# A change to a kernel

A Trainium2 kernel in raw Bass. Each change is traced through the code before it is run; then its result is given, and at the end why.

## The inputs

The reference program's inputs, by name, type and shape:

~~~text
x: float32 [2, 256, 512]
ctx_4096: float32 [2, 512, 512]
L0_attn_norm_w: float32 [512]
L0_attn_in_proj_w: float32 [18560, 512]
L0_attn_conv_w: float32 [10240, 4]
L0_attn_conv_b: float32 [10240]
L0_attn_dt_bias: float32 [128]
L0_attn_A_log: float32 [128]
L0_attn_Dp: float32 [128]
L0_attn_gnorm_w: float32 [8192]
L0_attn_out_proj_w: float32 [512, 8192]
L0_xattn_x1_scale: float32 [1]
L0_xattn_x1_zp: float32 [1]
L0_xattn_x2_scale: float32 [1]
L0_xattn_x2_zp: float32 [1]
L0_ffn_up: float32 [16, 32, 128]
L0_ffn_down: float32 [16, 128, 32]
L0_ffn_perm: int32 [512]
~~~

## The kernel

This version passes the check below. Parts that the changes do not touch are left out, as marked.

~~~python
from contextlib import ExitStack
import concourse.bass as bass
from concourse import mybir
F32 = mybir.dt.float32
F32R = mybir.dt.float32r
BF16 = mybir.dt.bfloat16
I32 = mybir.dt.int32
ALU = mybir.AluOpType
ACT = mybir.ActivationFunctionType
P = 128
BATCH, SEQ, D = 2, 256, 512
TOK = BATCH * SEQ
TT = TOK // P
DK = D // P
GROUPS, HEADS, HD = 8, 128, 64
GH = HEADS // GROUPS
INNER = HEADS * HD
GC = INNER // GROUPS
CT = GC // P
STEPS = GROUPS * CT
TAPS = 4
PAR = TAPS + 1
NIN = 2 + 2 * CT
NCONV = 2 + CT
LEAD = 1
LEAD_CONV = 2
EARLY = 6
EPS = 1e-5
W_RING, RAW_RING = 6, 6
WO_RING, RAWO_RING = 4, 2
E_RING = 4
MASKED = -1e30
CTX = 512
FH, FD, FM = 16, 32, 128
WARM = 16
WARM_A, WARM_B = 18, 20
MAGIC = 1.5 * 2.0 ** 23
B_STEP, C_STEP = 4, 6
FIRST_STEPS = 4
FIRST_LOADED, FIRST_CAST = 14, 13
def wait(eng, sem, value):
    if isinstance(value, int) and value <= 0:
        return
    eng.wait_ge(sem, value)
def is_first(n):
    return isinstance(n, int) and n == 0
def is_last(n):
    return isinstance(n, int) and n == GROUPS - 1
def extra_of(n, t):
    if is_last(n):
        return None
    return {B_STEP: ("B", t), C_STEP: ("C", t)}.get(t)
def before(n):
    return n - 1
def step_tiles(n, t):
    if t == CT:
        return [(n, ("g", CT - 1))]
    extra = extra_of(n, t)
    back = (0, ("C0", 0)) if is_first(n) and t == 0 else (n, ("g", t - 1)) if t else (n - 1, ("g", CT - 1))
    return [(n, ("h", t))] + ([(n, extra)] if extra else []) + [back]
def following(n, t):
    if is_last(n):
        return step_tiles(n, t + 1) if t < CT else []
    return step_tiles(n, t + 1) if t + 1 < CT else step_tiles(n + 1, 0)
def prepared_at(n, t):
    return following(n, t)[-1:] if is_first(n) and t == FIRST_STEPS else following(n, t)
def after_following(n, t):
    if is_last(n):
        return step_tiles(n, t + 2) if t + 2 <= CT else []
    return step_tiles(n, t + 2) if t + 2 < CT else step_tiles(n + 1, t + 2 - CT)
def body_tiles(n):
    return [tile for t in range(CT) for _, tile in step_tiles(n, t)] + ([("g", CT)] if is_last(n) else [])
def first_stream():
    return [("B0", 0)] + body_tiles(0)
def place(n, tile):
    if tile == ("g", CT - 1):
        return (n, NIN - 2) if is_last(n) else (n + 1, 1)
    return n, body_tiles(n).index(tile)
def ring_index(n, tile):
    return 0 if tile[0] == "B0" else LEAD + place(n, tile)[1]
def tile_index(n, tile):
    return 0 if tile[0] == "B0" else NIN * place(n, tile)[0] + ring_index(n, tile)
def conv_order(n, tile):
    if tile[0] == "B0":
        return 0
    order = [x for x in body_tiles(n) if x[0] != "g"].index(tile)
    return order + (1 if is_first(n) else LEAD_CONV)
def conv_index(n, tile):
    return NCONV * n + conv_order(n, tile)
def param_slot(tile):
    return {"B": 0, "C": 1, "B0": 0, "C0": 1}.get(tile[0], 2 + tile[1])
def lagged(n, t, lag):
    return (n, t - lag) if t >= lag else (n - 1, t - lag + CT)
def decoder_layer(nc, x, ctx_in, w_in, w_dt, w_out, conv_first, conv_par, norm_w, dt_bias, a_log, d_skip,
                  gnorm, quant, up, down, perm, perm_by_part, out):
    acs_dram = nc.dram_tensor("acs_rows", [HEADS, 3, BATCH, P], F32, kind="Internal").ap()
    with ExitStack() as ctx:
        def sb(name, shape, dt=F32):
            return ctx.enter_context(nc.sbuf_tensor(name, shape, dt))
        def psum(name, shape):
            return ctx.enter_context(nc.psum_tensor(name, shape, F32))
        def sem(name):
            return ctx.enter_context(nc.semaphore(name))
# ... lines 104 to 110 left out
        wo_hi = sb("wo_hi", [P, WO_RING, D], F32R)
        wo_lo = sb("wo_lo", [P, WO_RING, D], F32R)
        hid = sb("hid", [P, 4, TOK])
        gate = sb("gate", [P, 4, TOK])
        bc = sb("bc", [P, 2, TOK])
        th = sb("th", [P, 2, TOK])
        gth = sb("gth", [P, TOK])
        hdt = sb("hdt", [P, 2, TT, P])
        gm = sb("gm", [P, 3, BATCH, P])
        e = sb("e", [P, E_RING, 2, 3, BATCH, P])
        z = sb("z", [P, 2, TOK])
        z_hi = sb("z_hi", [P, 4, TOK], F32R)
        z_lo = sb("z_lo", [P, 4, TOK], F32R)
        sq = sb("sq", [P, TOK])
        sqsum = sb("sqsum", [P, TOK])
        ident_b = sb("ident_b", [P, P], BF16)
        ident = sb("ident", [P, P])
        ones = sb("ones", [P, 1])
        conv0 = sb("conv0", [P, 2 * PAR])
# ... lines 130 to 163 left out
        negrow = sb("negrow", [1, P])
        q2 = sb("q2", [P, BATCH * DK, D], BF16)
        ps_in = psum("ps_in", [P, 2, 512])
        ps_o = psum("ps_o", [P, TT, 512])
        ps_y = psum("ps_y", [P, 512])
        ps_t = psum("ps_t", [P, 512])
        s_x = [sem(f"x_loaded{t}") for t in range(TT)]
# ... lines 171 to 173 left out
        s_rawo = [sem(f"rawo_loaded{i}") for i in range(RAWO_RING)]
        s_rows = [sem(f"rows_loaded{i}") for i in range(E_RING)]
        s_ctx = [sem(f"context_loaded{i}") for i in range(2)]
        s_hi = sem("w_hi_done")
# ... lines 178 to 183 left out
        s_taps = sem("taps_done")
        s_cth = sem("conv_tanh_done")
        s_conv = sem("conv_done")
        s_gth = sem("gate_tanh_done")
        s_gate = sem("gate_done")
        s_t = sem("turn_ready")
        s_tf = sem("turn_free")
        s_sc = sem("scores_ready")
        s_gm = sem("scores_masked")
        s_msk = sem("rows_masked")
        s_exp = sem("exp_done")
        s_ma = sem("decay_diagonal_ready")
        s_mb = sem("decay_off_ready")
        s_y = sem("y_ready")
        s_z1 = sem("y_free")
        s_z = sem("z_done")
        s_zhi = sem("z_hi_done")
        s_zlo = sem("z_lo_done")
        s_sq = sem("square_done")
# ... lines 203 to 225 left out
        s_skip = sem("skip_spread")
        s_pa = sem("prologue_scalar")
        s_pp = sem("prologue_gpsimd")
        s_acs = sem("acs_stored")
        s_dtw = sem("dt_weights_split")
        s_perm = sem("perm_loaded")
        s_pk = sem("perm_kept")
        s_iota = sem("numbers_ready")
        s_qd = sem("quant_params")
        s_cs = sem("context_scaled")
        s_cc = sem("context_rounded")
        s_q2 = sem("context_quantised")
        s_ffw = sem("ffn_loaded")
        s_tp = sem("take_put_ready")
        s_uph = sem("up_hi_done")
        s_upl = sem("up_lo_done")
        s_cq = sem("q2_sums_ready")
        s_cr = sem("q2_sums_kept")
        s_ev = sem("variance_ready")
# ... lines 245 to 293 left out
        def out_bank(t):
            return ps_o[:, t, :]
        def feature_bank(k):
            return (ps_in[:, 0, :], ps_in[:, 1, :], ps_y[:, :], ps_t[:, :])[k]
        def up_banks(i):
            return ps_o[:, 2 * (i % 2):2 * (i % 2) + 2, :]
        def w_slot(n, tile):
            return ring_index(n, tile) % W_RING
        def raw_count(n, tile):
            if tile[0] == "B0":
                return 16
            return (NIN // RAW_RING * 16) * place(n, tile)[0] + 16 * (ring_index(n, tile) // RAW_RING + 1)
        def early(n, tile):
            return tile[0] == "B0" or (is_first(place(n, tile)[0]) and ring_index(n, tile) < EARLY)
        def in_bank(n, tile):
            i = ring_index(n, tile)
            if early(n, tile) and i >= 2:
                return ps_o[:, i - 2, :]
            return ps_in[:, i % 2, :]
        def conv_dst(tile):
            if tile[0] == "h":
                return hid[:, tile[1] % 4, :]
            return bc[:, {"B": 0, "C": 1}[tile[0][0]], :]
        def conv_par_of(tile):
            return (conv0, param_slot(tile) * PAR) if tile[0] in ("B0", "C0") else (curc, param_slot(tile) * PAR)
        block = ctx.enter_context(nc.Block())
        @block.sync
        def _(sp):
            def load_in(n, tile):
                j = tile_index(n, tile)
                wait(sp, s_lo, j - RAW_RING + 1)
                sp.dma_start(raw[:, w_slot(n, tile), :], w_in[bass.ds(j, 1), :, :].rearrange("a p c -> (a p) c"))\
                  .then_inc(s_raw[w_slot(n, tile)], 16)
# ... lines 327 to 331 left out
            loads = [(nw[:, :], norm_w), (hcol[:, 0:1], dt_bias), (hcol[:, 1:2], a_log), (conv0[:, :], conv_first),
                     (d2[:, :], d_skip), (gn_in[:, :], gnorm), (convp[:, :, :], conv_par),
                     (qs[:, :], quant.partition_broadcast(P))]
            for dst, src in loads:
                sp.dma_start(dst, src).then_inc(s_par, 16)
            def load_out(m, q):
                wait(sp, s_olo, CT * m + q - RAWO_RING + 1)
                sp.dma_start(rawo[:, q % RAWO_RING, :], w_out[bass.ds(CT * m + q, 1), :, :]
                             .rearrange("a p c -> (a p) c")).then_inc(s_rawo[q % RAWO_RING], 16)
            def load_rows(m, q):
                u = CT * m + q
                wait(sp, s_y, u - E_RING + 1)
                row = acs_dram[bass.ds(2 * u, 2), :, :, :].rearrange("h k b i -> (h k b i)")
                sp.dma_start(e[:, q % E_RING, :, :, :, :].rearrange("p h k b i -> p (h k b i)"),
                             row.partition_broadcast(P)).then_inc(s_rows[q % E_RING], 16)
            def load_context(c):
                wait(sp, s_q2, c - 1)
                sp.dma_start(craw[:, c % 2, :], ctx_in[c // DK, (c % DK) * P:(c % DK + 1) * P, :])\
                  .then_inc(s_ctx[c % 2], 16)
            def store_acs():
                sp.wait_ge(s_dtv, 3)
                for k in range(3):
                    sp.dma_start(acs_dram[:, k, :, :], acs.rearrange("p (b c i) -> p c b i", b=BATCH, c=2)
                                 [:, min(k, 1), :, :]).then_inc(s_acs, 16)
            def step(n, t):
                if t + 1 < CT:
                    load_rows(n, t + 1)
                if t + 1 == CT and not is_last(n):
                    load_rows(n + 1, 0)
                for tile in after_following(n, t):
                    load_in(*tile)
                load_out(*lagged(n, t, 1))
                if is_last(n):
                    load_context(t)
            def load_first(lo, hi):
                for tile in first_stream()[lo:hi]:
                    load_in(0, tile)
# ... lines 369 to 374 left out
            load_first(11, 12)
            sp.wait_ge(s_acs, 16 * 3)
            for q in range(3):
                load_rows(0, q)
# ... lines 379 to 401 left out
        def _(pool):
# ... lines 403 to 406 left out
            pool.wait_ge(s_pp, 3)
            pool.affine_select(out=ident[:, :], in_=ident[:, :], compare_op=ALU.not_equal, fill=1.0, base=0,
                               pattern=[[-1, P]], channel_multiplier=1).then_inc(s_pp, 1)
            pool.affine_select(out=sel[:, :], in_=sel[:, :], compare_op=ALU.is_ge, fill=0.0, base=0,
                               pattern=[[1, P]], channel_multiplier=-HD).then_inc(s_pp, 1)
            pool.wait_ge(s_pp, 5)
            pool.affine_select(out=sel[:, :], in_=sel[:, :], compare_op=ALU.is_ge, fill=0.0, base=HD - 1,
                               pattern=[[-1, P]], channel_multiplier=HD).then_inc(s_pp, 1)
            pool.iota(iota_row[:, :], [[1, D]], base=0, channel_multiplier=0,
                      allow_small_or_imprecise_dtypes=True).then_inc(s_iota, 1)
            pool.iota(dcol[:, :], [[P, DK]], base=0, channel_multiplier=1,
                      allow_small_or_imprecise_dtypes=True).then_inc(s_iota, 1)
            for k, two in enumerate((slice(0, 2), slice(2, 4))):
                pool.wait_ge(s_var, 2 * k + 2)
                pool.tensor_tensor(rstds[:, :, two], rstds[:, :, two], half[:, :, two], ALU.pow).then_inc(s_rst, 1)
            pool.wait_ge(s_pa, 2)
            pool.wait_ge(s_nt, TT)
            pool.tensor_tensor(wo_lo[:, dt_slot, :], wdt_raw, wo_hi[:, dt_slot, :].bitcast(F32),
                               ALU.subtract).then_inc(s_dtw, 1)
            def split(j, slot):
                pool.wait_ge(s_hi, j + 1)
                wait(pool, s_in, j - W_RING + 1)
                pool.tensor_tensor(w_lo[:, slot, :], raw[:, slot, :], w_hi[:, slot, :].bitcast(F32),
                                   ALU.subtract).then_inc(s_lo, 1)
            def split_in(n, tile):
                split(tile_index(n, tile), w_slot(n, tile))
            def split_out(m, q):
                u = CT * m + q
                pool.wait_ge(s_ohi, u + 1)
                wait(pool, s_ou, u - WO_RING + 1)
                pool.tensor_tensor(wo_lo[:, q % WO_RING, :], rawo[:, q % RAWO_RING, :],
                                   wo_hi[:, q % WO_RING, :].bitcast(F32), ALU.subtract).then_inc(s_olo, 1)
            def rows_arrived(m, q):
                pool.wait_ge(s_rows[q % E_RING], 16 * (CT // E_RING * m + q // E_RING + 1))
            def mask_rows(m, q):
                for k in (0, 2):
                    d = e[:, q % E_RING, :, k, :, :]
                    last = pool.affine_select(out=d, in_=d, compare_op=ALU.is_ge, fill=MASKED, base=0,
                                              pattern=[[0, 2], [0, BATCH], [1, P]], channel_multiplier=-1)
                last.then_inc(s_msk, 1)
            def decays_off(m, q):
                u = CT * m + q
                pool.wait_ge(s_exp, 2 * u + 1)
                if q == 0:
                    pool.wait_ge(s_gm, 2 * m + 2)
                o = e[:, q % E_RING, :, 1, :, :].rearrange("p h b i -> p h (b i)")
                pool.tensor_tensor(o, o, gm[:, 1, :, :].rearrange("p b i -> p (b i)").unsqueeze(1)
                                   .broadcast_to([P, 2, BATCH * P]), ALU.mult).then_inc(s_mb, 1)
            def add_square(m, q):
                pool.wait_ge(s_sq, CT * m + q + 1)
                if q > 1:
                    pool.wait_ge(s_sqs, (CT - 1) * m + q - 1)
                pool.tensor_tensor(sqsum[:, :], sqsum[:, :], sq[:, :], ALU.add).then_inc(s_sqs, 1)
            def group_rms(m):
                pool.wait_ge(s_ms, m + 1)
                pool.tensor_tensor(rgrp[:, :], ssum[:, :], half[:, 0, :], ALU.pow).then_inc(s_r, 1)
            def step(n, t):
                tiles = prepared_at(n, t)
                decays_off(*lagged(n, t, 2))
                if t == 3:
                    group_rms(n - 1)
                for tile in tiles[:-1]:
                    split_in(*tile)
                rows_arrived(n, t)
                split_in(*tiles[-1])
                m, q = lagged(n, t, 3)
                if q:
                    add_square(m, q)
                mask_rows(n, t)
                split_out(*lagged(n, t, 2))
            def split_first(lo, hi):
                for tile in first_stream()[lo:hi]:
                    split_in(0, tile)
            def mask_first(q):
                rows_arrived(0, q)
                mask_rows(0, q)
            split_first(0, 7)
            split_out(0, 0)
            split_first(7, 9)
            mask_first(0)
            mask_first(1)
            decays_off(0, 0)
            split_first(9, 10)
            decays_off(0, 1)
            mask_first(2)
            mask_first(3)
            split_first(10, 12)
            split_out(0, 1)
            split_first(12, FIRST_CAST)
            for t in range(FIRST_STEPS, CT):
                step(0, t)
            with pool.Fori(1, GROUPS - 1) as n:
                for t in range(CT):
                    step(n, t)
            for t in range(CT):
# ... lines 502 to 511 left out
            group_rms(last_m)
            for k, tiles in enumerate((slice(0, 2), slice(2, 4), slice(0, 2), slice(2, 4))):
                pool.wait_ge(s_ev, k + 1)
                pool.tensor_tensor(rstd[:, tiles], rstd[:, tiles], half[:, 0, tiles], ALU.pow).then_inc(s_ep, 1)
        @block.scalar
        def _(act):
            def cast(j, slot, loaded):
                act.wait_ge(s_raw[slot], loaded)
                wait(act, s_in, j - W_RING + 1)
                act.activation(w_hi[:, slot, :], raw[:, slot, :], ACT.Copy).then_inc(s_hi, 1)
            def cast_in(n, tile):
                cast(tile_index(n, tile), w_slot(n, tile), raw_count(n, tile))
            def cast_out(m, q):
                act.wait_ge(s_rawo[q % RAWO_RING], (CT // RAWO_RING * 16) * m + 16 * (q // RAWO_RING + 1))
                wait(act, s_ou, CT * m + q - WO_RING + 1)
                act.activation(wo_hi[:, q % WO_RING, :], rawo[:, q % RAWO_RING, :], ACT.Copy).then_inc(s_ohi, 1)
            def tap0(n, tile):
                act.wait_ge(s_in, tile_index(n, tile) + 1)
                if tile == ("h", 0):
                    act.wait_ge(s_curc, n + 1)
                if tile[0] == "h":
                    wait(act, s_z1, CT * n + tile[1] - 3)
                else:
                    act.wait_ge(s_sc, 2 * n + 2)
                at = param_slot(tile) * PAR
                act.activation(conv_dst(tile), in_bank(n, tile), ACT.Identity, scale=curc[:, at + 3:at + 4],
                               bias=curc[:, at + 4:at + 5]).then_inc(s_tap0, 1)
            def tanh_of(c, order, dst):
                act.wait_ge(s_taps, c + 1)
                wait(act, s_conv, c - 1)
                act.activation(th[:, order % 2, :], dst, ACT.Tanh, scale=0.5).then_inc(s_cth, 1)
            def conv_tanh(n, tile):
                tanh_of(conv_index(n, tile), conv_order(n, tile), conv_dst(tile))
            def tap0_first(tile):
                act.wait_ge(s_in, tile_index(0, tile) + 1)
                par, at = conv_par_of(tile)
                act.activation(conv_dst(tile), in_bank(0, tile), ACT.Identity, scale=par[:, at + 3:at + 4],
                               bias=par[:, at + 4:at + 5]).then_inc(s_tap0, 1)
            def gate_tanh(m, q):
                act.wait_ge(s_in, tile_index(m, ("g", q)) + 1)
                wait(act, s_gate, CT * m + q)
                act.activation(gth[:, :], in_bank(m, ("g", q)), ACT.Tanh, scale=0.5).then_inc(s_gth, 1)
            def exps(m, q):
                u = CT * m + q
                act.wait_ge(s_msk, u + 1)
                if q == 0:
                    act.wait_ge(s_curg, 2 * m + 2)
                for late in (0, 1):
                    for hh in range(2):
                        for b in range(BATCH):
                            h = 2 * q + hh
                            a = e[:, q % E_RING, hh, 2, b, :] if late else e[:, q % E_RING, hh, 0:2, b, :]
                            last = act.activation(a, a, ACT.Exp, bias=nag[:, 2 * b + late, h:h + 1])
                    last.then_inc(s_exp, 1)
            def z_high_and_square(m, q):
                u = CT * m + q
                act.wait_ge(s_z, u + 1)
                wait(act, s_ou, u - 3)
                act.activation(z_hi[:, q % 4, :], z[:, q % 2, :], ACT.Copy,
                               scale=curs[:, CT + q:CT + q + 1]).then_inc(s_zhi, 1)
                if q == 0:
                    wait(act, s_ss, m)
                else:
                    wait(act, s_sqs, (CT - 1) * m + q - 1)
                act.activation(sqsum[:, :] if q == 0 else sq[:, :], z[:, q % 2, :], ACT.Square).then_inc(s_sq, 1)
            def context_scale(c):
                act.wait_ge(s_ctx[c % 2], 16 * (c // 2 + 1))
                act.wait_ge(s_qd, 1)
                act.activation(craw[:, c % 2, :], craw[:, c % 2, :], ACT.Relu, scale=qd[:, 1:2], bias=qs[:, 3:4])\
                   .then_inc(s_cs, 1)
            def context_keep(c):
                act.wait_ge(s_cc, c + 1)
                act.activation(q2[:, c, :], craw[:, c % 2, :], ACT.Identity, bias=offset[:, :]).then_inc(s_q2, 1)
            def dt_exp():
                act.wait_ge(s_dtv, 1)
                act.activation(sp_e, sp_a, ACT.Exp, scale=-1.0).then_inc(s_dta, 1)
            def dt_log():
                act.wait_ge(s_dtv, 2)
                act.activation(sp_l, sp_w, ACT.Ln).then_inc(s_dta, 1)
            def dt_inverse():
                act.preload_act_table(ACT.Exp)
                act.wait_ge(s_dta, 2)
                act.activation(sp_r, sp_l, ACT.Exp, scale=-1.0).then_inc(s_dta, 1)
            def step(n, t):
                tiles = prepared_at(n, t)
                extra, earlier = extra_of(n, t), extra_of(n, t - 1)
                gate_tanh(*lagged(n, t, 2))
                for tile in tiles:
                    cast_in(*tile)
                if earlier:
                    conv_tanh(n, earlier)
                cast_out(*lagged(n, t, 2))
                if is_last(n) and t >= 2:
                    context_keep(t - 2)
                if is_last(n) and t >= 1:
                    context_scale(t - 1)
                tap0(n, ("h", t))
                exps(*lagged(n, t, 1))
                conv_tanh(n, ("h", t))
                if extra:
                    tap0(n, extra)
                z_high_and_square(*lagged(n, t, 2))
            def cast_first(lo, hi):
                for tile in first_stream()[lo:hi]:
                    cast_in(0, tile)
# ... lines 617 to 676 left out
            def norm_scale(t):
                act.wait_ge(s_aff, t // 2 + 1)
                act.activation(e1[:, t, :], res[:, t, :], ACT.Relu, scale=qa[:, t:t + 1],
                               bias=qb[:, t:t + 1]).then_inc(s_x1, 1)
# ... lines 681 to 703 left out
        def _(dve):
            chain = [0]
            def step_of(ins):
                chain[0] += 1
                ins.then_inc(s_v, 1)
                dve.wait_ge(s_v, chain[0])
# ... lines 710 to 712 left out
            for k, pair in enumerate(((0, 1), (2, 3))):
# ... lines 714 to 720 left out
                dve.wait_ge(s_v, 4 * k + 4)
                dve.tensor_scalar(rstds[:, 0, two], mv[:, two, 1], EPS, None, ALU.add).then_inc(s_var, 1)
                dve.wait_ge(s_var, 2 * k + 1)
                dve.scalar_tensor_tensor(rstds[:, 1, two], rstds[:, 0, two], EPS, mv[:, two, 1], ALU.mult, ALU.add)\
# ... lines 725 to 740 left out
            def start_residual(k):
                dve.tensor_scalar(res[:, k, :], res[:, k, :], resc[:, 0, k:k + 1], resc[:, 1, k:k + 1],
                                  ALU.mult, ALU.subtract).then_inc(s_res, 1)
            def dt_abs():
                dve.wait_ge(s_dt, 1)
                step_of(dve.tensor_scalar(sp_v, ps_y[:, :], hcol[:, 0:1], None, ALU.add))
                dve.scalar_tensor_tensor(sp_a, sp_v, -1.0, sp_v, ALU.mult, ALU.max).then_inc(s_dtv, 1)
            def dt_w():
                dve.wait_ge(s_dta, 1)
                dve.tensor_scalar(sp_w, sp_e, 1.0, None, ALU.add).then_inc(s_dtv, 1)
                dve.wait_ge(s_dtv, 2)
                step_of(dve.tensor_scalar(sp_a, sp_w, -1.0, None, ALU.add))
                step_of(dve.tensor_tensor(sp_c, sp_e, sp_a, ALU.subtract))
            def dt_sum():
                dve.wait_ge(s_dta, 3)
                step_of(dve.tensor_tensor(sp_c, sp_c, sp_r, ALU.mult))
                step_of(dve.tensor_tensor(sp_c, sp_c, sp_l, ALU.add))
                step_of(dve.scalar_tensor_tensor(dt_h, sp_v, 0.0, sp_c, ALU.max, ALU.add))
                step_of(dve.tensor_scalar(r1, dt_h, hcol[:, 2:3], -1.0, ALU.mult, ALU.mult))
            def dt_scan():
                for b in range(BATCH):
                    seq = slice(b * SEQ, (b + 1) * SEQ)
                    last = dve.tensor_tensor_scan(acs[:, seq], one_row[:, seq], r1[:, seq], 0.0, ALU.mult, ALU.add)
                last.then_inc(s_dtv, 1)
            def dt_keep():
                dve.wait_ge(s_dtt, 1)
                dve.tensor_scalar(naT[:, :, :], ps_t[:, :].rearrange("p (c h) -> p c h", c=TT), -1.0, None,
                                  ALU.mult).then_inc(s_dtT, 1)
                dve.wait_ge(s_dtt, 2)
                dve.tensor_scalar(dtT[:, :, :], ps_y[:, :].rearrange("p (c h) -> p c h", c=TT), 0.5, None,
                                  ALU.mult).then_inc(s_dtT, 1)
                dve.wait_ge(s_dtT, 2)
            def skip_params():
                dve.wait_ge(s_skip, 1)
                step_of(dve.tensor_scalar(skipgn[:, :, 0:CT], ps_t[:, 0:GROUPS * CT]
                                          .rearrange("p (g t) -> p g t", g=GROUPS), 0.5, None, ALU.mult))
# ... lines 777 to 792 left out
            def context_round(c):
                dve.wait_ge(s_cs, c + 1)
                dve.tensor_scalar(craw[:, c % 2, :], craw[:, c % 2, :], 255.0, MAGIC, ALU.min, ALU.add)\
                   .then_inc(s_cc, 1)
            def one_hot(k):
                if k == 0:
                    dve.wait_ge(s_iota, 2)
                    dve.wait_ge(s_pk, 2)
                    dve.wait_ge(s_in, LEAD + NIN * GROUPS - 1)
                dve.tensor_scalar(take[:, k, :], perm_row[:, :], dcol[:, k:k + 1], None, ALU.is_equal)\
                   .then_inc(s_tp, 1)
                dve.tensor_scalar(put[:, k, :], iota_row[:, :], perm_col[:, k:k + 1], None, ALU.is_equal)\
                   .then_inc(s_tp, 1)
            def taps_of(c, dst, bank, par, at):
                dve.wait_ge(s_tap0, c + 1)
                y = dst.rearrange("p (b s) -> p b s", b=BATCH)
                src = bank.rearrange("p (b s) -> p b s", b=BATCH)
                for a in range(1, TAPS):
                    last = dve.scalar_tensor_tensor(y[:, :, a:], src[:, :, 0:SEQ - a], par[:, at + 3 - a:at + 4 - a],
                                                    y[:, :, a:], ALU.mult, ALU.add)
                    if a < TAPS - 1:
                        last.then_inc(s_vt, 1)
                        dve.wait_ge(s_vt, (TAPS - 2) * c + a)
                last.then_inc(s_taps, 1)
            def silu_of(c, order, dst):
                dve.wait_ge(s_cth, c + 1)
                dve.scalar_tensor_tensor(dst, th[:, order % 2, :], 1.0, dst, ALU.add, ALU.mult).then_inc(s_conv, 1)
            def taps(n, tile):
                taps_of(conv_index(n, tile), conv_dst(tile), in_bank(n, tile), *conv_par_of(tile))
            def conv_silu(n, tile):
                silu_of(conv_index(n, tile), conv_order(n, tile), conv_dst(tile))
            def gated(m, q):
                dve.wait_ge(s_gth, CT * m + q + 1)
                dve.scalar_tensor_tensor(gate[:, q % 4, :], gth[:, :], 1.0, in_bank(m, ("g", q)), ALU.add, ALU.mult)\
                   .then_inc(s_gate, 1)
            def turned(m, q):
                u = CT * m + q
                dve.wait_ge(s_t, u + 1)
                wait(dve, s_y, u - 1)
                dve.tensor_tensor(
                    hdt[:, q % 2, :, :].rearrange("p c (h d) -> p c h d", h=2),
                    ps_t[:, :].rearrange("p (c h d) -> p c h d", c=TT, h=2),
                    dtg[:, :, 2 * q:2 * q + 2].unsqueeze(3).broadcast_to([P, TT, 2, HD]),
                    ALU.mult).then_inc(s_tf, 1)
            def masked_first_half(n):
                wait(dve, s_mb, CT * n)
                wait(dve, s_ma, CT * n)
                dve.wait_ge(s_sc, 2 * n + 1)
                src = ps_t[:, :].rearrange("p (b i) -> p b i", b=BATCH)
                dve.tensor_scalar(gm[:, 0:2, :, :].rearrange("p k b i -> p b k i"),
                                  src.rearrange("p b (k i) -> p b k i", k=2), 0.25, None, ALU.mult).then_inc(s_gm, 1)
            def masked_second_half(n):
                dve.wait_ge(s_sc, 2 * n + 2)
                dve.tensor_scalar(gm[:, 2, :, :].rearrange("p b i -> p (b i)"), ps_y[:, 0:BATCH * P], 0.25, None,
                                  ALU.mult).then_inc(s_gm, 1)
            def decays_diagonal(m, q):
                u = CT * m + q
                dve.wait_ge(s_exp, 2 * u + 2)
                if q == 0:
                    dve.wait_ge(s_gm, 2 * m + 2)
                a = e[:, q % E_RING, :, 0::2, :, :].rearrange("p h k b i -> p h k (b i)")
                g = gm[:, 0::2, :, :].rearrange("p k b i -> p k (b i)").unsqueeze(1)\
                    .broadcast_to([P, 2, 2, BATCH * P])
                dve.tensor_tensor(a, a, g, ALU.mult).then_inc(s_ma, 1)
            def conv_params(n):
                dve.wait_ge(s_tap0, LEAD_CONV + NCONV * n)
                dve.wait_ge(s_taps, LEAD_CONV + NCONV * n)
                dve.tensor_copy(curc[:, :], convp[:, bass.ds(n, 1), :].rearrange("p a c -> p (a c)"))\
                   .then_inc(s_curc, 1)
                dve.wait_ge(s_curc, n + 1)
            def group_params(n):
                wait(dve, s_exp, 2 * CT * n)
                wait(dve, s_tf, CT * n)
                dve.tensor_copy(dtg[:, :, :], dtT[:, :, bass.ds(n * GH, GH)]).then_inc(s_curg, 1)
                dve.tensor_copy(nag[:, :, :], naT[:, :, bass.ds(n * GH, GH)]).then_inc(s_curg, 1)
                dve.wait_ge(s_curg, 2 * n + 2)
            def ssd_params(m):
                wait(dve, s_zhi, CT * m)
                wait(dve, s_zlo, CT * m)
                dve.tensor_copy(curs[:, :], skipgn[:, bass.ds(m, 1), :].rearrange("p a c -> p (a c)"))\
                   .then_inc(s_curs, 1)
                dve.wait_ge(s_curs, m + 1)
            def skip_and_gate(m, q):
                u = CT * m + q
                dve.wait_ge(s_y, u + 1)
                wait(dve, s_sq, u - 1)
                dve.scalar_tensor_tensor(z[:, q % 2, :], hid[:, q % 4, :], curs[:, q:q + 1], ps_y[:, :],
                                         ALU.mult, ALU.add).then_inc(s_z1, 1)
                dve.wait_ge(s_z1, u + 1)
                dve.tensor_tensor(z[:, q % 2, :], z[:, q % 2, :], gate[:, q % 4, :], ALU.mult).then_inc(s_z, 1)
            def z_low(m, q):
                u = CT * m + q
                dve.wait_ge(s_zhi, u + 1)
                wait(dve, s_ou, u - 3)
                dve.scalar_tensor_tensor(z_lo[:, q % 4, :], z[:, q % 2, :], curs[:, CT + q:CT + q + 1],
                                         z_hi[:, q % 4, :].bitcast(F32), ALU.mult, ALU.subtract).then_inc(s_zlo, 1)
            def mean_square(m):
                dve.wait_ge(s_ss, m + 1)
                dve.tensor_scalar(ssum[:, :], ps_t[:, 0:TT], 1.0 / (4 * GC), EPS, ALU.mult, ALU.add)\
                   .then_inc(s_ms, 1)
            def add_output(t):
                dve.scalar_tensor_tensor(res[:, t, :], out_bank(t), rgrp[:, t:t + 1], res[:, t, :],
                                         ALU.mult, ALU.add).then_inc(s_of, 1)
            def step(n, t):
                extra, earlier = extra_of(n, t), extra_of(n, t - 1)
                if t == 0:
                    conv_params(n)
                decays_diagonal(*lagged(n, t, 2))
                gated(*lagged(n, t, 2))
                if t == 2:
                    ssd_params(n)
                if t == 1:
                    group_params(n)
                if earlier:
                    conv_silu(n, earlier)
                if t == 3:
                    dve.wait_ge(s_r, n)
                    dve.wait_ge(s_ou, CT * n)
                    for k in range(TT):
                        add_output(k)
                turned(*lagged(n, t, 1))
                taps(n, ("h", t))
                if is_first(n):
                    start_residual(t - FIRST_STEPS)
                skip_and_gate(*lagged(n, t, 2))
                if extra:
                    taps(n, extra)
                conv_silu(n, ("h", t))
                z_low(*lagged(n, t, 2))
                if t == 1:
                    masked_first_half(n)
                    masked_second_half(n)
                if t == 2:
                    mean_square(n - 1)
                if is_last(n) and t >= 1:
                    context_round(t - 1)
# ... lines 929 to 984 left out
            mean_square(last_m)
            def variance(tiles):
                dve.wait_ge(s_v, chain[0])
                for t in tiles:
                    dve.bn_aggr(mv[:, t, :], stats[:, t, :]).then_inc(s_v, 1)
                chain[0] += 2
                dve.wait_ge(s_v, chain[0])
                two = slice(tiles[0], tiles[0] + 2)
                dve.tensor_scalar(rstd[:, two], mv[:, two, 1], EPS, None, ALU.add).then_inc(s_ev, 1)
            def statistics(t):
                dve.bn_stats(stats[:, t, :], res[:, t, :]).then_inc(s_v, 1)
                chain[0] += 1
            def quant_scales(tiles):
                two = slice(tiles[0], tiles[0] + 2)
                step_of(dve.tensor_scalar(qa[:, two], rstd[:, two], qd[:, 0:1], None, ALU.mult))
                step_of(dve.tensor_tensor(qb[:, two], mv[:, two, 0], qa[:, two], ALU.mult))
                dve.tensor_scalar(qb[:, two], qb[:, two], -1.0, qs[:, 1:2], ALU.mult, ALU.add).then_inc(s_aff, 1)
            def round_norm(t):
                dve.wait_ge(s_x1, t + 1)
                step_of(dve.tensor_scalar(e1[:, t, :], e1[:, t, :], 255.0, MAGIC, ALU.min, ALU.add))
                dve.tensor_scalar(q1[:, t, :], e1[:, t, :], -(MAGIC + 128.0), None, ALU.add).then_inc(s_q1, 1)
            def normalise(t):
                dve.wait_ge(s_ep, 3 + t // 2)
                dve.tensor_scalar(e1[:, t, :], res[:, t, :], mv[:, t, 0:1], rstd[:, t:t + 1],
                                  ALU.subtract, ALU.mult).then_inc(s_f, 1)
# ... lines 1010 to 1030 left out
            def add_product(t):
                dve.wait_ge(s_pr, t + 1)
                step_of(dve.scalar_tensor_tensor(res[:, t, :], out_bank(t), qd[:, 4:5], res[:, t, :],
                                                 ALU.mult, ALU.add))
                statistics(t)
# ... lines 1036 to 1056 left out
            for k in range(DK):
                dve.wait_ge(s_dn, k + 1)
                src = feature_bank(k)
                step_of(dve.tensor_copy(f_hi[:, k, :], src))
                dve.tensor_tensor(f_lo[:, k, :], src, f_hi[:, k, :].bitcast(F32), ALU.subtract).then_inc(s_dlo, 1)
            for t in range(TT):
                dve.wait_ge(s_fin, t + 1)
# ... lines 1064 to 1066 left out
        def _(pe):
            def split3(dst, lhs, rhs, first, last):
                (lh, ll), (rh, rl) = lhs, rhs
                pe.matmul(dst, lh, rh, start=first, stop=False)
                pe.matmul(dst, lh, rl, start=False, stop=False)
                return pe.matmul(dst, ll, rh, start=False, stop=last)
# ... lines 1073 to 1090 left out
            def project_tile(j, slot, bank):
                pe.wait_ge(s_lo, j + 1)
                for k in range(DK):
                    cols = slice(k * P, (k + 1) * P)
                    last = split3(bank, (w_hi[:, slot, cols], w_lo[:, slot, cols]), (h_hi[:, k, :], h_lo[:, k, :]),
                                  k == 0, k == DK - 1)
                last.then_inc(s_in, 1)
# ... lines 1098 to 1113 left out
            def project(n, tile):
                bank_taken_from(n, tile)
                project_tile(tile_index(n, tile), w_slot(n, tile), in_bank(n, tile))
            def dt_turn():
                pe.wait_ge(s_dtv, 3)
                pe.wait_ge(s_v, 2 * TT + 8)
                for part, bank in ((acs, ps_t), (dt_h, ps_y)):
                    for t in range(TT):
                        last = pe.transpose(bank[:, t * P:(t + 1) * P], part[:, t * P:(t + 1) * P], ident[:, :])
                    last.then_inc(s_dtt, 1)
            def turn(m, q):
                u = CT * m + q
                pe.wait_ge(s_conv, conv_index(m, ("h", q)) + 1)
                wait(pe, s_tf, u)
                if q == 1 or q == 0 and is_first(m):
                    pe.wait_ge(s_gm, 2 * m + 1)
                if q == 2:
                    wait(pe, s_ms, m)
                for c in range(TT):
                    last = pe.transpose(ps_t[:, c * P:(c + 1) * P], hid[:, q % 4, c * P:(c + 1) * P], ident[:, :])
                last.then_inc(s_t, 1)
            def scores(n):
                pe.wait_ge(s_conv, LEAD_CONV + NCONV * n + (1 if is_first(n) else 0))
                if is_first(n):
                    pe.wait_ge(s_dtT, 2)
                else:
                    pe.wait_ge(s_tf, CT * n + 1)
                for b in range(BATCH):
                    at = b * SEQ
                    last = pe.matmul(ps_t[:, at:at + SEQ], bc[:, 0, at:at + P], bc[:, 1, at:at + SEQ],
                                     start=True, stop=True)
                last.then_inc(s_sc, 1)
                wait(pe, s_z1, CT * n)
                for b in range(BATCH):
                    at = b * SEQ + P
                    last = pe.matmul(ps_y[:, b * P:(b + 1) * P], bc[:, 0, at:at + P], bc[:, 1, at:at + P],
                                     start=True, stop=True)
                last.then_inc(s_sc, 1)
            def outputs(m, q):
                u = CT * m + q
                pe.wait_ge(s_tf, u + 1)
                pe.wait_ge(s_ma, u + 1)
                pe.wait_ge(s_mb, u + 1)
                wait(pe, s_z1, u)
                if q == 0:
                    pe.wait_ge(s_gm, 2 * m + 2)
                for b in range(BATCH):
                    at = b * SEQ
                    for half_seq in range(2):
                        for hh in range(2):
                            rows_ = slice(HD * hh, HD * (hh + 1))
                            w = hdt[:, q % 2, 2 * b + half_seq, HD * hh:HD * (hh + 1)]
                            if half_seq == 0:
                                last = pe.matmul(ps_y[rows_, at:at + SEQ], w, e[:, q % E_RING, hh, 0:2, b, :],
                                                 start=True, stop=False, skip_group_check=True)
                            else:
                                last = pe.matmul(ps_y[rows_, at + P:at + SEQ], w, e[:, q % E_RING, hh, 2, b, :],
                                                 start=False, stop=True, skip_group_check=True)
                last.then_inc(s_y, 1)
            def token_sums(m):
                pe.wait_ge(s_tf, CT * (m + 1) + 2)
                pe.wait_ge(s_sqs, (CT - 1) * (m + 1))
                for t in range(TT):
                    last = pe.matmul(ps_t[:, t:t + 1], sqsum[:, t * P:(t + 1) * P], ones[:, :],
                                     start=True, stop=True)
                last.then_inc(s_ss, 1)
            def last_token_sums():
                pe.wait_ge(s_tf, STEPS)
                pe.wait_ge(s_sqs, (CT - 1) * GROUPS - 1)
                pe.wait_ge(s_sq, STEPS)
                for t in range(TT):
                    for part in (sqsum, sq):
                        last = pe.matmul(ps_t[:, t:t + 1], part[:, t * P:(t + 1) * P], ones[:, :],
                                         start=(part is sqsum), stop=(part is sq))
                last.then_inc(s_ss, 1)
# ... lines 1189 to 1204 left out
            def step(n, t):
                tiles = step_tiles(n, t)
                project(*tiles[0])
                turn(*lagged(n, t, 1))
                outputs(*lagged(n, t, 2))
                for tile in tiles[1:]:
                    project(*tile)
                if t == 1:
                    scores(n)
                if t == 2:
                    token_sums(n - 1)
                out_tile(*lagged(n, t, 3))
            def project_first(lo, hi):
                for tile in first_stream()[lo:hi]:
                    project(0, tile)
# ... lines 1220 to 1247 left out
            def keep_busy(bank, count):
                for _ in range(count):
                    pe.matmul(bank, ones_b[:, :], q2[:, 0, :], start=True, stop=True, skip_group_check=True)
            pe.wait_ge(s_q2, BATCH * DK)
            pe.wait_ge(s_taps, LEAD_CONV + NCONV * GROUPS - 2)
            pe.wait_ge(s_gate, STEPS)
# ... lines 1254 to 1306 left out
            def up_pair(i):
                k, heads = i // 2, (2 * (i % 2), 2 * (i % 2) + 1)
                pe.wait_ge(s_plo, k + 1)
                wait(pe, s_gl, i - 1)
                for w, p in ((up_hi, p_hi), (up_hi, p_lo), (up_lo, p_hi)):
                    for j in heads:
                        r = slice(FD * j, FD * (j + 1))
                        last = pe.matmul(ps_o[:, j, :], w[r, k, :], p[r, k, :], start=(w is up_hi and p is p_hi),
                                         stop=(w is up_lo), skip_group_check=True)
                last.then_inc(s_up, 1)
            def down_product(k):
                pe.wait_ge(s_gl, 2 * k + 2)
                for h in range(4 * k, 4 * k + 4):
                    last = pe.matmul(feature_bank(k)[FD * (h % 4):FD * (h % 4) + FD, :], down_sb[:, h, :],
                                     gel[h // 2][:, h % 2, :], start=True, stop=True, skip_group_check=True)
                last.then_inc(s_dn, 1)
            def put_back(k, t):
                pe.wait_ge(s_dlo, k + 1)
                for part in (f_hi, f_lo):
                    last = pe.matmul(out_bank(t), part[:, k, t * P:(t + 1) * P], put[:, k, :],
                                     start=(k == 0 and part is f_hi), stop=(k == DK - 1 and part is f_lo),
                                     skip_group_check=True)
                if k == DK - 1:
                    last.then_inc(s_fin, 1)
# ... lines 1331 to 1341 left out
_INS = ["x", "ctx", "w_in", "w_dt", "w_out", "conv_first", "conv_par", "norm_w", "dt_bias", "a_log", "d_skip",
        "gnorm", "quant", "up", "down", "perm", "perm_by_part"]
def lay_out(np, i):
    w = np.asarray(i["L0_attn_in_proj_w"])
    bcn = GROUPS * P
    def tiles(rows):
        r = rows.reshape(-1, P, DK, P)
        return r.transpose(0, 3, 2, 1)
# ... lines 1350 to 1386 left out
def kernel(**inputs):
# ... lines 1388 to 1393 left out
    for name in _INS:
        a = np.ascontiguousarray(laid[name])
        arrays[f"in_{name}"] = a
        args.append(nc.dram_tensor(f"in_{name}", a.shape, mybir.dt.from_np(a.dtype), kind="ExternalInput").ap())
    args.append(nc.dram_tensor("out_x", (TOK, D), F32, kind="ExternalOutput").ap())
# ... lines 1399 to 1402 left out
~~~

## The check

Each version is built for the chip and then run in the instruction-level simulator with its race detector on. The run must end, and the outputs must be finite and agree with the reference within bounds. A version can fail by a data race, a semaphore race, a deadlock, NaN or inf, wrong values, a read of memory that it has not written, or a refusal by the build. The simulator fills memory that was never written with NaN and refuses most reads of bytes that still belong to an earlier tile.

## Change 1, to the kernel above

~~~diff
--- before.py
+++ after.py
@@ -29,7 +29,6 @@
 W_RING, RAW_RING = 6, 6
 WO_RING, RAWO_RING = 4, 2
 E_RING = 4
-MASKED = -1e30
 CTX = 512
 FH, FD, FM = 16, 32, 128
 WARM = 16
@@ -117,6 +116,7 @@
         gth = sb("gth", [P, TOK])
         hdt = sb("hdt", [P, 2, TT, P])
         gm = sb("gm", [P, 3, BATCH, P])
+        causal = sb("causal", [P, 2, P])
         e = sb("e", [P, E_RING, 2, 3, BATCH, P])
         z = sb("z", [P, 2, TOK])
         z_hi = sb("z_hi", [P, 4, TOK], F32R)
@@ -190,7 +190,6 @@
         s_tf = sem("turn_free")
         s_sc = sem("scores_ready")
         s_gm = sem("scores_masked")
-        s_msk = sem("rows_masked")
         s_exp = sem("exp_done")
         s_ma = sem("decay_diagonal_ready")
         s_mb = sem("decay_off_ready")
@@ -232,6 +231,7 @@
         s_pk = sem("perm_kept")
         s_iota = sem("numbers_ready")
         s_qd = sem("quant_params")
+        s_causal = sem("causal_ready")
         s_cs = sem("context_scaled")
         s_cc = sem("context_rounded")
         s_q2 = sem("context_quantised")
@@ -352,7 +352,7 @@
                 sp.wait_ge(s_dtv, 3)
                 for k in range(3):
                     sp.dma_start(acs_dram[:, k, :, :], acs.rearrange("p (b c i) -> p c b i", b=BATCH, c=2)
-                                 [:, min(k, 1), :, :]).then_inc(s_acs, 16)
+                                 [:, 1 - k % 2, :, :]).then_inc(s_acs, 16)
             def step(n, t):
                 if t + 1 < CT:
                     load_rows(n, t + 1)
@@ -416,6 +416,10 @@
                       allow_small_or_imprecise_dtypes=True).then_inc(s_iota, 1)
             pool.iota(dcol[:, :], [[P, DK]], base=0, channel_multiplier=1,
                       allow_small_or_imprecise_dtypes=True).then_inc(s_iota, 1)
+            pool.memset(causal[:, :, :], 0.25).then_inc(s_causal, 1)
+            pool.wait_ge(s_causal, 1)
+            pool.affine_select(out=causal[:, 0, :], in_=causal[:, 0, :], compare_op=ALU.is_ge, fill=0.0, base=0,
+                               pattern=[[1, P]], channel_multiplier=-1).then_inc(s_causal, 1)
             for k, two in enumerate((slice(0, 2), slice(2, 4))):
                 pool.wait_ge(s_var, 2 * k + 2)
                 pool.tensor_tensor(rstds[:, :, two], rstds[:, :, two], half[:, :, two], ALU.pow).then_inc(s_rst, 1)
@@ -436,21 +440,13 @@
                 wait(pool, s_ou, u - WO_RING + 1)
                 pool.tensor_tensor(wo_lo[:, q % WO_RING, :], rawo[:, q % RAWO_RING, :],
                                    wo_hi[:, q % WO_RING, :].bitcast(F32), ALU.subtract).then_inc(s_olo, 1)
-            def rows_arrived(m, q):
-                pool.wait_ge(s_rows[q % E_RING], 16 * (CT // E_RING * m + q // E_RING + 1))
-            def mask_rows(m, q):
-                for k in (0, 2):
-                    d = e[:, q % E_RING, :, k, :, :]
-                    last = pool.affine_select(out=d, in_=d, compare_op=ALU.is_ge, fill=MASKED, base=0,
-                                              pattern=[[0, 2], [0, BATCH], [1, P]], channel_multiplier=-1)
-                last.then_inc(s_msk, 1)
             def decays_off(m, q):
                 u = CT * m + q
                 pool.wait_ge(s_exp, 2 * u + 1)
                 if q == 0:
                     pool.wait_ge(s_gm, 2 * m + 2)
-                o = e[:, q % E_RING, :, 1, :, :].rearrange("p h b i -> p h (b i)")
-                pool.tensor_tensor(o, o, gm[:, 1, :, :].rearrange("p b i -> p (b i)").unsqueeze(1)
+                o = e[:, q % E_RING, :, 2, :, :].rearrange("p h b i -> p h (b i)")
+                pool.tensor_tensor(o, o, gm[:, 2, :, :].rearrange("p b i -> p (b i)").unsqueeze(1)
                                    .broadcast_to([P, 2, BATCH * P]), ALU.mult).then_inc(s_mb, 1)
             def add_square(m, q):
                 pool.wait_ge(s_sq, CT * m + q + 1)
@@ -465,31 +461,21 @@
                 decays_off(*lagged(n, t, 2))
                 if t == 3:
                     group_rms(n - 1)
-                for tile in tiles[:-1]:
+                for tile in tiles:
                     split_in(*tile)
-                rows_arrived(n, t)
-                split_in(*tiles[-1])
                 m, q = lagged(n, t, 3)
                 if q:
                     add_square(m, q)
-                mask_rows(n, t)
                 split_out(*lagged(n, t, 2))
             def split_first(lo, hi):
                 for tile in first_stream()[lo:hi]:
                     split_in(0, tile)
-            def mask_first(q):
-                rows_arrived(0, q)
-                mask_rows(0, q)
             split_first(0, 7)
             split_out(0, 0)
             split_first(7, 9)
-            mask_first(0)
-            mask_first(1)
             decays_off(0, 0)
             split_first(9, 10)
             decays_off(0, 1)
-            mask_first(2)
-            mask_first(3)
             split_first(10, 12)
             split_out(0, 1)
             split_first(12, FIRST_CAST)
@@ -553,14 +539,14 @@
                 act.activation(gth[:, :], in_bank(m, ("g", q)), ACT.Tanh, scale=0.5).then_inc(s_gth, 1)
             def exps(m, q):
                 u = CT * m + q
-                act.wait_ge(s_msk, u + 1)
+                act.wait_ge(s_rows[q % E_RING], 16 * (CT // E_RING * m + q // E_RING + 1))
                 if q == 0:
                     act.wait_ge(s_curg, 2 * m + 2)
                 for late in (0, 1):
                     for hh in range(2):
                         for b in range(BATCH):
                             h = 2 * q + hh
-                            a = e[:, q % E_RING, hh, 2, b, :] if late else e[:, q % E_RING, hh, 0:2, b, :]
+                            a = e[:, q % E_RING, hh, 0, b, :] if late else e[:, q % E_RING, hh, 1:3, b, :]
                             last = act.activation(a, a, ACT.Exp, bias=nag[:, 2 * b + late, h:h + 1])
                     last.then_inc(s_exp, 1)
             def z_high_and_square(m, q):
@@ -839,21 +825,24 @@
                 wait(dve, s_ma, CT * n)
                 dve.wait_ge(s_sc, 2 * n + 1)
                 src = ps_t[:, :].rearrange("p (b i) -> p b i", b=BATCH)
-                dve.tensor_scalar(gm[:, 0:2, :, :].rearrange("p k b i -> p b k i"),
-                                  src.rearrange("p b (k i) -> p b k i", k=2), 0.25, None, ALU.mult).then_inc(s_gm, 1)
+                dve.wait_ge(s_causal, 2)
+                dve.tensor_tensor(gm[:, 1:3, :, :].rearrange("p k b i -> p b k i"),
+                                  src.rearrange("p b (k i) -> p b k i", k=2),
+                                  causal[:, :, :].unsqueeze(1).broadcast_to([P, BATCH, 2, P]),
+                                  ALU.mult).then_inc(s_gm, 1)
             def masked_second_half(n):
                 dve.wait_ge(s_sc, 2 * n + 2)
-                dve.tensor_scalar(gm[:, 2, :, :].rearrange("p b i -> p (b i)"), ps_y[:, 0:BATCH * P], 0.25, None,
-                                  ALU.mult).then_inc(s_gm, 1)
+                dve.tensor_tensor(gm[:, 0, :, :], ps_y[:, 0:BATCH * P].rearrange("p (b i) -> p b i", b=BATCH),
+                                  causal[:, 0:1, :].broadcast_to([P, BATCH, P]), ALU.mult).then_inc(s_gm, 1)
             def decays_diagonal(m, q):
                 u = CT * m + q
                 dve.wait_ge(s_exp, 2 * u + 2)
                 if q == 0:
                     dve.wait_ge(s_gm, 2 * m + 2)
-                a = e[:, q % E_RING, :, 0::2, :, :].rearrange("p h k b i -> p h k (b i)")
-                g = gm[:, 0::2, :, :].rearrange("p k b i -> p k (b i)").unsqueeze(1)\
-                    .broadcast_to([P, 2, 2, BATCH * P])
-                dve.tensor_tensor(a, a, g, ALU.mult).then_inc(s_ma, 1)
+                a = e[:, q % E_RING, :, 0:2, :, :].rearrange("p h k b i -> p h (k b i)")
+                g = gm[:, 0:2, :, :].rearrange("p k b i -> p (k b i)").unsqueeze(1)\
+                    .broadcast_to([P, 2, 2 * BATCH * P])
+                dve.scalar_tensor_tensor(a, a, 1.0, g, ALU.min, ALU.mult).then_inc(s_ma, 1)
             def conv_params(n):
                 dve.wait_ge(s_tap0, LEAD_CONV + NCONV * n)
                 dve.wait_ge(s_taps, LEAD_CONV + NCONV * n)
@@ -1164,10 +1153,10 @@
                             rows_ = slice(HD * hh, HD * (hh + 1))
                             w = hdt[:, q % 2, 2 * b + half_seq, HD * hh:HD * (hh + 1)]
                             if half_seq == 0:
-                                last = pe.matmul(ps_y[rows_, at:at + SEQ], w, e[:, q % E_RING, hh, 0:2, b, :],
+                                last = pe.matmul(ps_y[rows_, at:at + SEQ], w, e[:, q % E_RING, hh, 1:3, b, :],
                                                  start=True, stop=False, skip_group_check=True)
                             else:
-                                last = pe.matmul(ps_y[rows_, at + P:at + SEQ], w, e[:, q % E_RING, hh, 2, b, :],
+                                last = pe.matmul(ps_y[rows_, at + P:at + SEQ], w, e[:, q % E_RING, hh, 0, b, :],
                                                  start=False, stop=True, skip_group_check=True)
                 last.then_inc(s_y, 1)
             def token_sums(m):
~~~

### Trace

1. Hunks in order.
- `MASKED` is removed.
- `causal` is added: [P, 2, P] F32, 1 KiB per partition.
- `s_msk` is removed and `s_causal` is added.
- `store_acs` selects half `1 - k % 2` instead of `min(k, 1)`.
- Pool gains a `memset` and an `affine_select` on `causal`.
- `rows_arrived` and `mask_rows` go. `decays_off` moves from plane 1 to plane 2 of `e` and `gm`.
- Pool `step` loses the row wait and the mask, and `mask_first` goes with its four calls.
- `exps` waits on `s_rows`. Its late plane is 0 and its early planes are 1:3.
- `gm` is filled by two `tensor_tensor` ops against `causal`.
- `decays_diagonal` works on planes 0:2 with min 1.0, then mult.
- `outputs` reads planes 1:3, then plane 0.

2. Plane meanings. `1 - k % 2` gives k=0 → half 1, k=1 → half 0, k=2 → half 1. So plane 1 must be the first diagonal block, plane 2 the off-diagonal block (queries in half 1, keys in half 0), and plane 0 the second diagonal.
- `exps` with late=0 uses planes 1:3 and `nag[:, 2 * b]`, the keys of half 0.
- late=1 uses plane 0 and `nag[:, 2 * b + 1]`, the keys of half 1.
- `outputs` with half_seq 0 sends planes 1 and 2 to columns at:at+256, so half 0 and then half 1. half_seq 1 sends plane 0 to at+128:at+256.
All three agree with the store.

3. `gm` planes. `src` from `ps_t` is split as b, k, i, with k=0 the first diagonal and k=1 the off block. The destination `gm[:, 1:3]` puts k=0 in plane 1 and k=1 in plane 2. `causal[:, 0]` multiplies the first and `causal[:, 1]`, all 0.25, the second. `ps_y[:, 0:256]` goes to plane 0 with `causal[:, 0:1]`. These match the planes of `e`. The factor 0.25 is in `causal`, so nothing is scaled twice.

4. Is the mask oriented correctly? The old select had pattern [1, P] on i and multiplier -1, keeping i - p >= 0. The new one has the same pattern and base with fill 0.0. Element (p=5, i=4) gives -1 and becomes 0; (5, 5) gives 0 and keeps 0.25. Same triangle.

5. Who writes `causal` before DVE reads it? The memset raises `s_causal` to 1, and Pool waits for 1. The Trainium skill's GPSIMD page says consecutive Pool instructions are no barrier between cores, and this wait meets that. The select raises it to 2. DVE's `dve.wait_ge(s_causal, 2)` stands before the first read, and the second read follows on the same engine after that wait. Nothing writes `causal` later. Value 2 needs both increments, which are ordered.

6. Operand rules. The first new `tensor_tensor` has one PSUM input (`ps_t`) and one SBUF input, and so does the second. The Trainium skill's PSUM page allows one PSUM tensor input on VectorE. Shapes are [128, 2, 2, 128] for output, source and broadcast, three free dims each. The second is [128, 2, 128] on all three. Output is F32 in SBUF. In `decays_diagonal`, `a` is [P, 2, 512] with head stride 768, and planes 0:2 are adjacent so (k b i) merges. `g` is 512 contiguous values broadcast over 2 heads. All start at partition 0, so no quadrant differs. On Pool, `memset` and `affine_select` touch SBUF only.

7. Row arrival. For u=0, `exps(0, 0)` waits `s_rows[0]` >= 16. For q=4, m=0 it waits 32 on slot 0. For m=3, q=5 it waits 16*(6+1+1)=128 on slot 1, the eighth load. For m=7, q=7 it is 16*(14+1+1)=256 on slot 3. The formula equals the deleted Pool one. Could two loads of one slot share the count? `load_rows` for u waits `s_y` >= u-3, so outputs of u-4 are complete. That PE work waited `s_ma` and `s_mb`, which waited `s_exp`, after ACT's wait on the previous load. Each count is consumed before the next load starts.

8. Access inside one `e` slot. ACT's late=0 group writes planes 1 and 2, then `s_exp` is 2u+1. `decays_off` waits 2u+1 and touches plane 2 only, while ACT still writes plane 0, so they are disjoint. DVE waits 2u+2 and takes planes 0 and 1, disjoint from Pool's 2. PE waits for both. The increment sits on the last of four activations, and the skill's PSUM page calls the ScalarE queue strict FIFO. The boundary fits the planes on all engines.

9. Reuse of `gm`. For n=1 DVE waits `s_mb` >= 8 and `s_ma` >= 8 before rewriting planes 1:3 and 0. Plane 2 is read only by Pool (`s_mb`) and planes 0:2 by DVE (`s_ma`). Pool at q=0 waits `s_gm` >= 2m+2, both writes. Covered.

10. What did `s_msk` order besides rows? It made ACT follow Pool's earlier splits. ACT's casts wait `s_in`, which needs `s_lo`. `cast_out` waits `s_ou`, which lies behind the lo split. `sq` rewrites wait `s_sqs`, and the `sqsum` write waits `s_ss`, which PE raises after `s_sqs`. `nag` rewrites wait `s_exp`. Each keeps its own wait.

11. Deadlock? At SP step t, `load_rows(n, t + 1)` needs `s_y` through u-2, while ACT at step t needs rows for u-1, issued two SP steps earlier. Edges were removed and the same row edge moved. Pool's `causal` work is early and waits only on itself. In Pool's `step`, `for tile in tiles` covers the single-tile case at n=0, t=4, whose list is `following(n, t)[-1:]`. No cycle is added.

12. Unmasked exponents. For i < j the exponent acs[i] - acs[j] is positive, since `r1` is non-positive. It may pass about 88 and give inf. Does inf times 0 give NaN? The `ALU.min` with 1.0 comes first, so inf becomes 1, then times 0 is 0. Plane 2 has no min, but its queries follow all its keys, so the exponent is <= 0 and exp <= 1. For i >= j the true value is at most 1, so the clamp costs only rounding. An intermediate inf in planes 0 or 1 remains possible if decays are strong. The input scales are behind `lay_out`, left out, so its size cannot be fixed here.

13. Left-out lines: the tails of Pool and ACT are unseen. The printed Pool steps masked through t=7, so a tail has no row left to mask. `kernel`, `lay_out`, `bank_taken_from` and `out_tile` are left out or partly so. The 1 KiB growth is small.

14. Weighing. Planes, masks, counts and operands agree. The riskiest new access is the diagonal product on unmasked exponentials, closed by `dve.scalar_tensor_tensor(a, a, 1.0, g, ALU.min, ALU.mult)`. The remaining risk is an inf flagged between `exps` and that line. The forecast is a pass, with E the next most likely.

Verdict before the run: it passes the check (chance of passing: 79 in 100).

### Result

The version produced NaN or inf.

~~~text
NonfiniteError: dt.float32@e_set+256:[[6144, 128], [256, 2], [1, 128]]_acted has 4255 nonfinite elements, 12.9852294921875%
~~~

## Trying a fix

Step 12 found it and step 14 left it open: an intermediate inf. The message's offset 256 and pattern [256, 2], [1, 128] are planes 1:3 of slot 0, head 0, batch 0, as `exps` writes them; 4255 of 32768 elements overflow there, before `ALU.min` runs. The exponent must be clamped ahead of `ACT.Exp`, in plane 0 too.

~~~diff
--- before.py
+++ after.py
@@ -192,4 +192,5 @@
         s_gm = sem("scores_masked")
         s_exp = sem("exp_done")
+        s_fall = sem("decay_exponents_clamped")
         s_ma = sem("decay_diagonal_ready")
         s_mb = sem("decay_off_ready")
@@ -548,6 +549,10 @@
                             h = 2 * q + hh
                             a = e[:, q % E_RING, hh, 0, b, :] if late else e[:, q % E_RING, hh, 1:3, b, :]
-                            last = act.activation(a, a, ACT.Exp, bias=nag[:, 2 * b + late, h:h + 1])
-                    last.then_inc(s_exp, 1)
+                            last = act.activation(a, a, ACT.Relu, scale=-1.0, bias=nag[:, 2 * b + late, h:h + 1])
+                    last.then_inc(s_fall, 1)
+                for late, planes in enumerate((slice(1, 3), slice(0, 1))):
+                    act.wait_ge(s_fall, 2 * u + late + 1)
+                    a = e[:, q % E_RING, :, planes, :, :].rearrange("p h k b i -> p h (k b i)")
+                    act.activation(a, a, ACT.Exp, scale=-1.0).then_inc(s_exp, 1)
             def z_high_and_square(m, q):
                 u = CT * m + q
@@ -751,5 +756,5 @@
             def dt_keep():
                 dve.wait_ge(s_dtt, 1)
-                dve.tensor_scalar(naT[:, :, :], ps_t[:, :].rearrange("p (c h) -> p c h", c=TT), -1.0, None,
+                dve.tensor_scalar(naT[:, :, :], ps_t[:, :].rearrange("p (c h) -> p c h", c=TT), 1.0, None,
                                   ALU.mult).then_inc(s_dtT, 1)
                 dve.wait_ge(s_dtt, 2)
~~~

With `naT` holding acs[j], `ACT.Relu` at scale -1 gives max(acs[j] - acs[i], 0), and `ACT.Exp` at scale -1 then stays at or below 1 in all planes. `s_fall` orders each Exp after its Relus, and `s_exp` keeps two increments per tile. The risks are another reader of `naT` in left-out lines, the one added semaphore, and a fault hidden so far. The printed uses all agree, so a pass is likely. Chance of passing: 83 in 100.

The patched version passed the check.

The run confirms that no non-finite value is left and that the outputs hold; the patched version was not run on a chip. The patch cures the fault: the exponent is bounded before Exp in all planes, and Pool stays free of row masks. All eight Relus now come before the first Exp, so `decays_off` gets plane 2 behind the late Relus too. `ALU.min` is now redundant. That left-out lines do not read `naT` otherwise was not tested alone.

## Why change 1 failed

The check applies to what an ACT instruction writes, as the message shows: a non-finite result of ACT is refused before DVE can clamp it. Before the change, `mask_rows` filled the entries with i < j with `MASKED` ahead of `exps`, so exp gave 0 there.

On a chip (not run), an inf would be clamped to 1 and multiplied by the zero of `causal`, by the code's arithmetic, so likely only the checker objects.

The trace in hindsight. Step 12 saw the event, "It may pass about 88 and give inf", and answered it with "The `ALU.min` with 1.0 comes first, so inf becomes 1". Min comes before the multiply, not before the value is written by ACT and tested. The check as stated asks for finite outputs and also lists "NaN or inf" as a failure without limiting it to the outputs. Steps 12 and 14 both kept the intermediate inf as a risk, and step 14 still ranked a pass first.

The printed code hinted at a large exponent: for the entries with i < j the clamp `1.0, g, ALU.min, ALU.mult` is needed only where exp gives inf, because a finite value times the zero of `causal` is already 0, and the earlier kernel filled with `MASKED = -1e30` before exp rather than after. How large the exponent grows was not printed. Step 12 also took `r1` as non-positive, although the line that fills `hcol[:, 2:3]` is not shown; the result is consistent with it.

To carry over. When a mask moves from before an exponential to after it, see that the exponent of the entries no longer masked stays below overflow before the exponential is taken; under a check that tests intermediates, a later min or a multiply by zero does not excuse an inf.
